# A change to a kernel

A Trainium2 kernel in raw Bass. Each change is traced through the code before it is run; then its result is given, and at the end why.

## The kernel

This version passes the check below. Parts that the changes do not touch are left out, as marked.

~~~python
import concourse.bass as bass
from concourse import mybir
from contextlib import ExitStack
def conv_attn_ssm_moe(nc, x, xT, dw1, pw1, b1, dw2, pw2, b2, gamma, w_zdt, w_xbc, conv_w, conv_b,
                      dt_bias, a_log, d_skip, gnorm_w, norm_w, w_outT, routerT, w1T, w3T, w2T, out):
    fp32, bf16, f32r = mybir.dt.float32, mybir.dt.bfloat16, mybir.dt.float32r
    ALU, ACT, AX = mybir.AluOpType, mybir.ActivationFunctionType, mybir.AxisListType
    P = 128
    TILES = x.shape[0] // P
    NT = 8
    SEQ = NT * P
    C = x.shape[1]
    H, HD, NS = 8, 32, 32
    DI = H * HD
    TAPS = 4
    LAG = 6
    ATANH = [1.0, 0.33333157962211934, 0.20012429465084794, 0.1398064909942622, 0.14087686162896493]
    E, TOP = 8, 2
# ... lines 19 to 26 stand in the diff
    PAD = TOP * TOKENS
    LN_EPS, RMS_EPS, FLT_EPS = 1e-5, 1e-5, 1.1920928955078125e-07
    ctx = ExitStack()
    with ctx:
        def sb(name, shape, dt=fp32):
            return ctx.enter_context(nc.sbuf_tensor(name, shape, dt))
# ... lines 33 to 40 left out
        trib, onesb = sb("trib", [P, P], bf16), sb("onesb", [P, P], bf16)
# ... lines 42 to 54 left out
        XT, X = sb("XT", [P, SEQ]), sb("X", [P, NT, C])
        QH, QL = sb("QH", [P, 2, SEQ], f32r), sb("QL", [P, 2, SEQ], f32r)
        V = sb("V", [P, NT, C])
        PR, PT = sb("PR", [P, SEQ]), sb("PT", [P, SEQ])
        NM, RS, RG = sb("NM", [P, NT]), sb("RS", [P, NT]), sb("RG", [P, NT])
        TA = sb("TA", [P, NT, C])
# ... lines 61 to 64 left out
        TR = sb("TR", [P, NT, C])
# ... lines 66 to 68 left out
        SX = sb("SX", [P, 2, 3, 2 * P])
# ... lines 70 to 84 left out
        ED, M = sb("ED", [P, H, P]), sb("M", [P, H, P])
        ST, STE = sb("ST", [P, DI]), sb("STE", [P, DI])
        SQ, SS = sb("SQ", [P, DI]), sb("SS", [P, 1])
        RY = sb("RY", [P, 2, 2])
        YT = sb("YT", [P, 2, P])
        T2 = sb("T2", [P, TILES, C])
# ... lines 91 to 93 left out
        XA = sb("XA", [P, TOP, NT, ROW])
# ... lines 95 to 97 left out
        LG, PB, SA = (sb(n, [P, NT, E]) for n in ("LG", "PB", "SA"))
        OHS = sb("OHS", [P, NT, E], bf16)
        PM = sb("PM", [P, TOP, NT, E])
        OH = sb("OH", [P, TOP, NT, E])
        M8 = sb("M8", [P, NT, 8])
# ... lines 103 to 120 stand in the diff
        TBI = sb("TBI", [P, 2, SLOTS + 1], mybir.dt.int32)
        W1, W3 = sb("W1", [P, E * HID]), sb("W3", [P, E * HID])
        W2 = sb("W2", [P, E, len(HC), C])
        GX = sb("GX", [P, GROUP, ROW])
# ... lines 125 to 127 left out
        WS = XBC[:].rearrange("p m t -> p (m t)")[:, 0:4 * HID].rearrange("p (a w h) -> p a w h", a=2, w=2)
        HT = V[:].rearrange("p t c -> p (t c)")[:, 0:2 * len(HC) * P].rearrange("p (a k t) -> p a k t", a=2, t=P)
# ... lines 130 to 144 stand in the diff
                S[name] = sem(name)
            return S[name]
        def upto(eng, name, base, c):
            if not isinstance(base, int):
# ... lines 149 to 154 stand in the diff
            def __init__(self, eng, name, base, c, tiles, per_tile):
                self.eng, self.sem, self.n = eng, s(name), 0
                self.start, self.total = base * per_tile + c * per_tile, tiles * per_tile
            def did(self, ins, last=False):
                self.n += 1
                assert self.n < self.total
                if last:
                    ins.then_inc(self.sem, self.total - self.n + 1)
                    self.n = self.total
                else:
                    ins.then_inc(self.sem, 1)
            def settle(self):
                self.eng.wait_ge(self.sem, self.start + self.n)
            def then(self, ins, last=False):
                self.did(ins, last)
                self.settle()
        def there(base, c):
            return not isinstance(base, int) or 0 <= base + c < TILES
        def experts_of(eng, t):
            packed = eng.value_load(TBI[0:1, 1, bass.ds(t, 1)], min_val=0, max_val=E ** DIGITS - 1)
# ... lines 175 to 182 stand in the diff
            def load(dst, src):
                sp.dma_start(dst, src).then_inc(s("loaded"), 16)
            row = lambda v, n: v.rearrange("(a n) -> a n", a=1).broadcast_to([P, n])
            sp.dma_start(XT[:], xT[0:P, :]).then_inc(s("xT_loaded"), 16)
            xtok = x.rearrange("(t p) c -> p t c", p=P)
            for h in range(2):
                half = slice(h * NT // 2, (h + 1) * NT // 2)
                sp.dma_start(X[:, half, :], xtok[:, half, :]).then_inc(s(f"x{h}_loaded"), 16)
# ... lines 191 to 196 left out
            sp.wait_ge(s("zeroed"), 1)
            load(cw[:, 0:2, :], conv_w[0:2 * P, :].rearrange("(m p) k -> p m k", p=P))
            load(cw[0:2 * NS, 2, :], conv_w[2 * P:, :])
            for m in range(3):
                part = conv_b[m * P:min((m + 1) * P, DI + 2 * NS)]
# ... lines 202 to 208 left out
            def load_expert(dst, src):
                sp.dma_start(dst, src).then_inc(s("experts_loaded"), 16)
            load_expert(W1[:].rearrange("p (e h) -> p e h", e=E), w1T.rearrange("e c h -> c e h"))
            load_expert(W3[:].rearrange("p (e h) -> p e h", e=E), w3T.rearrange("e c h -> c e h"))
# ... lines 213 to 219 stand in the diff
                sp.dma_start(XT[:], xT[n * P:n * P + P, :]).then_inc(s("xT_loaded"), 16)
            for base in range(0, TILES - NT, NT):
                load_xT(base // NT + 1)
                sp.wait_ge(s("t_ready"), base + NT // 2)
# ... lines 224 to 259 stand in the diff
            def project_q(halves):
                for h in halves:
                    mm(pX[:, 512 * h:512 * h + 512], pw1s[:], XT[:, 512 * h:512 * h + 512], start=True, stop=True).then_inc(s("q_ps"), NT // 2)
# ... lines 263 to 266 left out
            def step(base, i):
# ... lines 268 to 346 left out
                if base == 0 and i == 5:
# ... lines 348 to 350 left out
                    mm(pd[:, 256 + 2 * E:256 + 3 * E], ones[:], rT[:], start=True, stop=True, skip_group_check=True).then_inc(s("woR_ps"), 1)
# ... lines 352 to 359 left out
                if front_a:
# ... lines 361 to 363 left out
                    upto(pe, "y2_ready", base, e + 1)
                    for j in range(2):
# ... lines 366 to 376 stand in the diff
                    upto(pe, "yT_ready", base, e + 1)
                    for m in range(2):
                        last = mm(pb[:, 0:C + E], YT[:, m, :], wo[:, m, :], start=m == 0, stop=m == 1)
# ... lines 380 to 400 left out
                if front_a:
# ... lines 402 to 404 left out
                    mm(pY[:, 0:256], wx[:, 2 * P:3 * P], XNT[:], start=True, stop=True).then_inc(s("xbc2_ps"), 2)
# ... lines 406 to 434 left out
            pe.wait_ge(s("table_ready"), 1)
            def x_T(t, j):
                j, t = j % GROUP, t + j // GROUP * GROUP
                pe.wait_ge(s(f"gx{j}_loaded"), t * 4 + 16)
                nc.tensor.transpose(pa[:, 0:P], GX[:, j, 0:C], ident[:]).then_inc(s("gxt_ps"), 1)
            def hidden(n, par, between):
# ... lines 441 to 447 left out
                for k, (h0, hn) in enumerate(HC):
                    last = mm(pY[0:hn, 512 * par + P * k:512 * par + P * k + P], WS[:, par, 1, h0:h0 + hn], GXT[:, par, :], start=True, stop=True, skip_group_check=True)
                last.then_inc(s("h3_ps"), 1)
            def result(n, par, expert):
# ... lines 452 to 457 stand in the diff
            def group(t):
                experts = experts_of(pe, t)
                for j in range(GROUP):
                    def between():
                        if not (isinstance(t, int) and t + j == SLOTS - 1):
                            x_T(t, j + 1)
# ... lines 464 to 474 stand in the diff
            A = nc.scalar.activation
            for dst, src in ((pcol[:, 4:5], gamma.rearrange("(a n) -> a n", a=1).broadcast_to([P, 1])), (pcol[:, 0:1], dw1.rearrange("(p a) -> p a", a=1)), (pw1s[:], pw1), (pcol[:, 2:3], b1.rearrange("(p a) -> p a", a=1)),
                             (pcol[:, 1:2], dw2.rearrange("(p a) -> p a", a=1)), (pw2s[:], pw2)):
                act.dma_start(dst, src).then_inc(s("q_loaded"), 16)
            def take_q(base, halves):
                for h in halves:
                    q = slice(512 * h, 512 * h + 512)
                    act.wait_ge(s("q_ps"), base + NT // 2 + NT // 2 * h)
                    A(QH[:, base // NT % 2, q], pX[:, q], ACT.Identity, bias=pcol[:, 2:3]).then_inc(s("qh_ready"), NT // 2)
            def step(base, i):
# ... lines 485 to 489 left out
                if there(base, o):
                    upto(act, "pT_ps", base, o + 1)
                    upto(act, "o_ps", base, o)
                    A(PT[:], pY[:], ACT.Copy).then_inc(s("pt_act"), 1)
                if i % 2 == 0 and there(base, k):
                    upto(act, "conv_ready", base, k + 2)
                    upto(act, "sx_ready", base, k)
                    A(TH[:], CV[:], ACT.Tanh).then_inc(s("th_ready"), 2)
                if front_b:
                    for j in range(2):
                        upto(act, "z_ps", base, fb + j + 1)
                        upto(act, "sz_ready", base, fb)
                        A(TZ[:, j, :], (pb, pd)[j][:, 0:DI], ACT.Tanh).then_inc(s("tz_ready"), 1)
# ... lines 503 to 511 stand in the diff
                if front_a and base == 0:
                    upto(act, "norm_ready", base, fa + 2)
# ... lines 514 to 517 left out
                if there(base, i):
# ... lines 519 to 521 left out
                    A(PR[:], pX[:], ACT.Exp, bias=NM[:, i:i + 1], accum_out=RS[:, i:i + 1]).then_inc(s("exp_ready"), 1)
                if i % 2 == 0 and there(base, k):
                    upto(act, "sx_ready", base, k + 2)
                    A(CTP[0:NS, kpar, :], SX[NS:2 * NS, kpar, 2, :], ACT.Copy).then_inc(s("bc_ready"), 2)
                if there(base, k):
                    upto(act, "xs_ready", base, k + 1)
                    upto(act, "state_ps", base, k)
                    A(BNAT[:], pa[:, 2 * P:3 * P], ACT.Copy).then_inc(s("bnat_ready"), 1)
                    upto(act, "m_ready", base, k)
                    A(GT[:], pa[:, 3 * P:4 * P], ACT.Copy).then_inc(s("gT_ready"), 1)
# ... lines 532 to 537 left out
                if decays:
                    upto(act, "cum1", base, d + 2)
                    A(ECUM[:, dpar], CT[:, 0], ACT.Exp)
                    A(ETOT[:, dpar], CT[:, 1], ACT.Exp).then_inc(s("ecum_ready"), 2)
# ... lines 542 to 557 left out
                if decays:
# ... lines 559 to 562 left out
                    A(DEC[:, dpar], R1b[:], ACT.Exp).then_inc(s("dec_exp"), 2)
                if front_b:
# ... lines 565 to 567 left out
                    last.then_inc(s("tr_ready"), 2)
# ... lines 569 to 580 left out
                if front_a:
                    fo = (fa % NT) * P + TAPS - 1
                    upto(act, "xbc2_ps", base, fa + 2)
                    A(XBC[:, 2, fo:fo + 256], pY[:, 0:256], ACT.Copy).then_inc(s("xbc2_evac"), 2)
                    upto(act, "xbc01_ps", base, fa + 2)
                    A(XBC[:, 0:2, fo:fo + 256], pc[:].rearrange("p (m t) -> p m t", m=2), ACT.Copy).then_inc(s("xbc01_evac"), 2)
                if i == 7 and there(base, -NT):
                    upto(act, "lsub_ready", base, 0)
                    A(PB[:], LG[:], ACT.Exp).then_inc(s("pexp_ready"), NT)
                if i == 0 and there(base, 0):
                    upto(act, "v_ps", base, NT)
                    upto(act, "o_ps", base, 0)
                    A(V[:].rearrange("p j c -> p (j c)"), pX[:], ACT.Copy).then_inc(s("v_copied"), NT)
# ... lines 594 to 600 stand in the diff
                    last = A(XA[:, 0, j, 0:C], T2[:, base + j, :], ACT.Identity, bias=rs2[:, 2, j:j + 1], scale=rs2[:, 1, j:j + 1])
                last.then_inc(s("xa_ready"), len(tiles))
            take_q(0, [0, 1])
            act.wait_ge(s("loaded"), 16 * NLOAD)
            A(hrow[:, 1, :], hrow[:, 1, :], ACT.Exp).then_inc(s("a_exp"), 1)
            act.wait_ge(s("masks"), 1)
            batches(act, step)
            def rows_T(n, par):
                act.wait_ge(s("gxt_ps"), n)
                A(GXT[:, par, :], pa[:, 0:P], ACT.Copy).then_inc(s("gxt_ready"), 1)
            def weights(par, expert):
                A(WS[:, par, 0, :], W1[:, bass.ds(expert * HID, HID)], ACT.Copy).then_inc(s("w1_ready"), 1)
            def silu(n, par):
                act.wait_ge(s("h1_ps"), n)
                A(SH[:, par, :], pX[:, 512 * par:512 * par + HP3], ACT.Silu).then_inc(s("silu_ready"), 1)
            def gate(t, j):
# ... lines 617 to 619 left out
                if not (isinstance(t, int) and t == 0):
                    act.wait_ge(s(f"ye{j}_scattered"), t * 4)
                A(YE[:, j, :], (pd, pb)[j % 2][:, 0:C], ACT.Copy, scale=GATE[:, j, 0:1]).then_inc(s("ye_ready"), 1)
            def group(t):
                experts = experts_of(act, t)
                for j in range(GROUP):
                    if not (isinstance(t, int) and t + j == SLOTS - 1):
                        weights((j + 1) % 2, experts[j + 2])
                        rows_T(t + j + 2, (j + 1) % 2)
                    silu(t + j + 1, j % 2)
                    if j >= 2:
# ... lines 631 to 652 stand in the diff
            g.memset(ident[:], 0.0).then_inc(s("filled"), 1)
            g.memset(cw[:], 0.0)
# ... lines 655 to 685 left out
            g.memset(EXPERT[:], 0.0).then_inc(s("iotas"), 1)
            g.memset(ZT[:], 0.0).then_inc(s("zt_ready"), 1)
# ... lines 688 to 690 left out
            g.iota(pidx[:], [[0, 1]], base=0, channel_multiplier=1, **lazy)
            g.iota(itile[:], [[1, SLOTS]], base=0, channel_multiplier=0, **lazy)
            g.iota(TB[:, 0, 0:2 * E], [[P, 2 * E]], base=PAD, channel_multiplier=1, **lazy).then_inc(s("iotas"), 1)
# ... lines 694 to 703 stand in the diff
                if a == 0:
                    norming[base] = Steps(pool, "norm2_steps", base, -NT, NT, 2)
                steps, n = norming[base], b - a
# ... lines 707 to 717 left out
                last.then_inc(s("rstd2_ready" if b == NT else "rstd2_first"), NT)
            def step(base, i):
# ... lines 720 to 730 stand in the diff
                    if k % NT != 0:
                        upto(pool, "st_ready", base, k)
                        upto(pool, "ecum_ready", base, k + 1)
                        g.tensor_tensor(v3(STE)[0:NS], v3(ST)[0:NS], ETOT[0:NS, par, half, :, None].broadcast_to([NS, H, HD]), ALU.mult).then_inc(s("ste_ready"), 1)
# ... lines 735 to 751 left out
                if there(base, e):
# ... lines 753 to 755 left out
                    g.tensor_scalar(RY[:, 0, 0:1], SS[:], 1.0 / DI, RMS_EPS, ALU.mult, ALU.add).then_inc(s("sst_ready"), 1)
# ... lines 757 to 761 left out
                if i == 3 and there(base, -2 * NT):
                    upto(pool, "slots_ready", base, -NT)
# ... lines 764 to 772 stand in the diff
                    upto(pool, "mv_ready", base, fn + 2)
                    steps = Steps(pool, "norm_steps", base, fn, 2, 2)
                    upto(pool, "tr_ready", base, fn)
# ... lines 776 to 783 left out
                    g.tensor_tensor(st[:, (fn // 2) % 2, 5, 0:4].rearrange("p (a b) -> p a b", a=2), st[:, (fn // 2) % 2, 4, 0:4].rearrange("p (a b) -> p a b", a=2),
                                    NMN[:, (base + fn) // NT % 2, None, fn % NT:fn % NT + 2].broadcast_to([P, 2, 2]), ALU.mult).then_inc(s("norm_ready"), 2)
                if i == 7 and there(base, NT):
                    bias_x(base + NT, 0)
                if i == 3 and there(base, 0) and base > 0:
                    bias_x(base, 1)
# ... lines 790 to 797 stand in the diff
            bias_x(0, 1)
            batches(pool, step)
            def put(t, j):
# ... lines 801 to 809 stand in the diff
            tt, ts, stt = v.tensor_tensor, v.tensor_scalar, v.scalar_tensor_tensor
            def take_ql(base, halves):
                for h in halves:
                    q = slice(512 * h, 512 * h + 512)
                    dve.wait_ge(s("qh_ready"), base + NT // 2 + NT // 2 * h)
                    stt(QL[:, base // NT % 2, q], pX[:, q], pcol[:, 2:3], QH[:, base // NT % 2, q].bitcast(fp32), ALU.add, ALU.subtract).then_inc(s("q_ready"), NT // 2)
            bc = lambda a: a[:, :, None].broadcast_to([P, NT, E])
            routing = {}
            def logits(base):
                routing[base - NT] = Steps(dve, "route_steps", base, -NT, NT, 4)
# ... lines 820 to 828 left out
            def below(b):
                routing[b].settle()
                tt(LG[:], LG[:], bc(r8[:, 0, :]), ALU.subtract).then_inc(s("lsub_ready"), NT)
# ... lines 832 to 855 left out
            def one_hots(b):
                routing[b].settle()
                for c_ in range(TOP):
                    last = tt(OH[:, c_], iota8[:, None, :].broadcast_to([P, NT, E]), bc(IXF[:, :, c_]), ALU.is_equal)
                routing[b].did(last)
            def both_hot(b):
                routing[b].settle()
# ... lines 863 to 869 stand in the diff
            def not_zero(b):
                routing[b].settle()
                routing[b].did(ts(r8[:, 4, :], r8[:, 3, :], 1e-9, None, ALU.add))
# ... lines 873 to 876 left out
            def gates(b):
                routing[b].settle()
                for c_ in range(TOP):
                    last = tt(XA[:, c_, :, C], M8[:, :, c_], r8[:, 5, :], ALU.mult)
# ... lines 881 to 895 stand in the diff
                front_b = i % 2 == 0 and there(base, fb)
                decays, routes = i % 2 == 1 and there(base, d), there(base, -2 * NT)
# ... lines 898 to 906 left out
                if decays:
                    upto(dve, "cum_ps", base, d + 2)
                    upto(dve, "dec_exp", base, d)
                    tt(CT[:].rearrange("p m a h -> p (m a) h"), pc[:, 0:4 * H].rearrange("p (n h) -> p n h", h=H),
                       hrow[:, 1:2, :].broadcast_to([P, 4, H]), ALU.mult).then_inc(s("cum1"), 2)
                if there(base, i):
                    upto(dve, "s_ready", base, i + 1)
                    upto(dve, "exp_ready", base, i - NT + 1)
                    v.tensor_reduce(NM[:, i:i + 1], pX[:], AX.X, ALU.max, negate=True).then_inc(s("nm_ready"), 1)
# ... lines 916 to 920 left out
                if i % 2 == 0 and there(base, k):
                    upto(dve, "th_ready", base, k + 2)
                    stt(SX[:, par].rearrange("p a b -> p (a b)"), TH[:].rearrange("p a b -> p (a b)"), 1.0, CV[:].rearrange("p a b -> p (a b)"), ALU.add, ALU.mult).then_inc(s("sx_ready"), 2)
                if front_b:
                    for j in range(2):
                        bank = (pb, pd)[j]
# ... lines 927 to 940 left out
                if front_b:
# ... lines 942 to 944 left out
                    steps = Steps(dve, "softplus_steps", base, fb, 2, 8)
# ... lines 946 to 1061 left out
                if there(base, e):
                    t2 = T2[:, base + e, :]
# ... lines 1064 to 1084 left out
                if base == 0 and i == 4:
                    dve.wait_ge(s("woT_ps"), 1)
                    v.tensor_copy(SQ[:], pd[:, 0:256]).then_inc(s("woT_ready"), 1)
                if i in (4, 6) and there(base, NT):
                    take_ql(base + NT, [i // 6])
                if there(base, k) and k % NT != 0:
                    upto(dve, "state_ps", base, k + 1)
                    upto(dve, "y2_ready", base, k)
                    tt(v3(YO), v3(pd), b3(ECUM), ALU.mult).then_inc(s("yo_ready"), 1)
# ... lines 1094 to 1099 left out
                if there(base, k):
                    if k % NT != 0:
                        upto(dve, "ste_ready", base, k + 1)
                        tt(ST[0:NS, :], STE[0:NS, :], pd[0:NS, DI:2 * DI], ALU.add).then_inc(s("st_ready"), 1)
                    else:
# ... lines 1105 to 1110 stand in the diff
            take_ql(0, [0, 1])
            dve.wait_ge(s("loaded"), 16 * NLOAD)
            dve.wait_ge(s("consts"), 1)
            dve.wait_ge(s("a_exp"), 1)
            ts(b2b[:], b2b[:], pcol[:, 4:5], None, ALU.mult).then_inc(s("b2_scaled"), 1)
# ... lines 1116 to 1123 left out
            for m in range(2):
                last = tt(diagD[:, m, :].rearrange("p (h d) -> p h d", d=HD), ident[:].rearrange("p (h d) -> p h d", d=HD),
                          hrow[:, 2, 4 * m:4 * m + 4, None].broadcast_to([P, 4, HD]), ALU.mult)
            last.then_inc(s("setup"), 1)
# ... lines 1128 to 1161 stand in the diff
                tt(HT[:, par].rearrange("p k t -> p (k t)"), SH[:, par, :], pY[:, 512 * par:512 * par + HP3], ALU.mult).then_inc(s("hh_ready"), 1)
            def weights(par, expert):
                v.tensor_copy(WS[:, par, 1, :], W3[:, bass.ds(expert * HID, HID)]).then_inc(s("w3_ready"), 1)
            def take_gates(t, j):
                dve.wait_ge(s(f"gx{j}_loaded"), t * 4 + 16)
                if not (isinstance(t, int) and t == 0):
                    dve.wait_ge(s(f"ye{j}_scattered"), t * 4)
                v.tensor_copy(DIX[:, j, :], GX[:, j, C + 1:C + 2])
                v.tensor_copy(GATE[:, j, :], GX[:, j, C:C + 1]).then_inc(s("dix_ready"), 1)
            def group(t):
                experts = experts_of(dve, t)
                for j in range(GROUP):
                    if not (isinstance(t, int) and t + j == SLOTS - 1):
# ... lines 1175 to 1193 stand in the diff
    from concourse import mybir as _mybir
    from concourse.bass_utils import run_bass_kernel_spmd as _run
# ... lines 1196 to 1227 left out
~~~

## The check

Each version is built for the chip and then run in the instruction-level simulator with its race detector on. The run must end, and the outputs must be finite and agree with the reference within bounds. A version can fail by a data race, a semaphore race, a deadlock, NaN or inf, wrong values, a read of memory that it has not written, or a refusal by the build. The simulator fills memory that was never written with NaN and refuses most reads of bytes that still belong to an earlier tile.

## Change 1, to the kernel above

~~~diff
--- before.py
+++ after.py
@@ -19,8 +19,14 @@
     HID = w1T.shape[2]
     HC = [(P * k, min(P, HID - P * k)) for k in range(-(-HID // P))]
     TOKENS = TILES * P
-    REGION = TOKENS + P
-    SLOTS = TOP * TILES + E
+    SPLIT = 6
+    PARTS = (SPLIT * NT, TILES - SPLIT * NT)
+    REGION = [tiles * P + P for tiles in PARTS]
+    FIRST_ROW = [0, E * REGION[0] + E * P]
+    COUNT = [TOP * tiles + E for tiles in PARTS]
+    FIRST_SLOT = [0, COUNT[0]]
+    SLOTS = sum(COUNT)
+    ROWS = FIRST_ROW[1] + E * REGION[1] + E * P
     ROW = C + 2
     GROUP = 4
     DIGITS = GROUP + 2
@@ -103,18 +109,18 @@
         IX = sb("IX", [P, NT, 8], mybir.dt.uint32)
         IXF = sb("IXF", [P, NT, TOP])
         r8 = sb("r8", [P, 6, NT])
-        OFF = sb("OFF", [P, E])
-        iota8, ebase = sb("iota8", [P, E]), sb("ebase", [P, E])
+        OFF, OFFE = sb("OFF", [P, E]), sb("OFFE", [P, E])
+        iota8, ebase = sb("iota8", [P, E]), sb("ebase", [P, 2, E])
         TOK = sb("TOK", [P, NT])
         SLF = sb("SLF", [P, TOP, NT])
         SL = sb("SL", [P, TOP, NT], mybir.dt.uint32)
         ZT = XA[:].rearrange("p a t c -> p (a t) c")
-        ZI = sb("ZI", [P, E], mybir.dt.uint32)
+        ZI = sb("ZI", [P, 2, E], mybir.dt.uint32)
         pidx = sb("pidx", [P, 1])
         NTE, CTE = sb("NTE", [P, E]), sb("CTE", [P, E])
         NTI = sb("NTI", [P, E], mybir.dt.int32)
         itile = sb("itile", [P, SLOTS])
-        GE = SX[:].rearrange("p a m t -> p (a m t)")[:, 0:SLOTS * E].rearrange("p (t e) -> p t e", e=E)
+        GE = [a[:, 0:n * E].rearrange("p (t e) -> p t e", e=E) for a, n in zip((TA[:].rearrange("p t c -> p (t c)"), SX[:].rearrange("p a m t -> p (a m t)")), COUNT)]
         TB = sb("TB", [P, 3, SLOTS])
         EXPERT = sb("EXPERT", [P, SLOTS + DIGITS])
         DIGS = sb("DIGS", [P, SLOTS + 1])
@@ -130,15 +136,17 @@
         YE = sb("YE", [P, GROUP, C])
         DIX = sb("DIX", [P, GROUP, 1], mybir.dt.uint32)
         GATE = sb("GATE", [P, GROUP, 1])
-        xg = nc.dram_tensor("rows_by_expert", [E * REGION + E * P, ROW], fp32, kind="Internal").ap()
+        xg = nc.dram_tensor("rows_by_expert", [ROWS, ROW], fp32, kind="Internal").ap()
         zt = nc.dram_tensor("padding_rows", [E * P, ROW], fp32, kind="Internal").ap()
         yg = nc.dram_tensor("results_by_choice", [PAD + 2 * E * P, C], fp32, kind="Internal").ap()
         pX, pY = ps("pX", [P, 2 * 512]), ps("pY", [P, 2 * 512])
         pa, pb, pc, pd = (ps(n, [P, 512]) for n in ("pa", "pb", "pc", "pd"))
         S = {}
         wide = lambda a, k: a[:, k * SEQ:(k + 1) * SEQ]
+        rows_ = XA[:].rearrange("p a t c -> p (a t c)")
         heads = lambda a: a[:].rearrange("p h t -> p (h t)")
-        Y01 = [[PR[:], PT[:]], [heads(ED), heads(M)], [wide(W1, 0), wide(W1, 1)], [wide(W3, 0), wide(W3, 1)]]
+        Y01 = [[PR[:], PT[:]], [heads(ED), heads(M)], [TR[:].rearrange("p t c -> p (t c)"), X[:].rearrange("p t c -> p (t c)")],
+               [rows_[:, 0:SEQ], rows_[:, SEQ:2 * SEQ]]]
         Y01 = [[a.rearrange("p (t c) -> p t c", c=C) for a in two] for two in Y01]
         def s(name):
             if name not in S:
@@ -149,6 +157,9 @@
                 eng.wait_ge(s(name), base + c)
             elif base + c > 0:
                 eng.wait_ge(s(name), min(base + c, TILES))
+        def rows_written(c_, b):
+            n = b // NT + 1
+            return (s(f"scattered{c_}"), 16 * NT * n) if n <= SPLIT else (s(f"late{c_}"), 16 * NT * (n - SPLIT))
         def apart(eng):
             eng.sem_inc(s("apart"), 1)
         class Steps:
@@ -175,8 +186,24 @@
             return [packed // E ** j % E for j in range(DIGITS)]
         block = ctx.enter_context(nc.Block())
         def batches(eng, step):
-            for i in range(TILES + 2 * NT - 1):
+            for i in range(TILES + NT):
                 step(i // NT * NT, i % NT)
+        PIECES = {1: 0, 2: 1, 3: 2, 4: 3}
+        LATE_ROWS = {g: (2 * (g - 5), 2 * (g - 5) + 1) for g in range(5, 5 + NT)}
+        TABLE = {6: 0, 7: 1, 8: 2}
+        LEAD, TURN = 13, FIRST_SLOT[1] // GROUP - 1
+        GROUPS = SLOTS // GROUP
+        ADDS = {TURN + 5 + b: b for b in range(SPLIT)}
+        HALF = NT * C // 2
+        def slot_groups(eng, group, between):
+            for g in range(LEAD):
+                group(g * GROUP)
+                between(g)
+            with eng.Fori(LEAD * GROUP, (TURN - 1) * GROUP + 1, GROUP) as t:
+                group(t)
+            for g in range(TURN, GROUPS):
+                group(g * GROUP)
+                between(g)
         NLOAD = 1 + 4 + 2 + 3 + 3 + 2 + 1 + 1
         @block.sync
         def _(sp):
@@ -213,7 +240,9 @@
             for k, (h0, hn) in enumerate(HC):
                 load_expert(W2[0:hn, :, k, :], w2T[:, h0:h0 + hn, :].rearrange("e h c -> h e c"))
             sp.wait_ge(s("zt_ready"), 2)
-            sp.dma_start(xg[E * REGION:, :].rearrange("(t p) c -> p t c", p=P), ZT[:, E:, :]).then_inc(s("zt_saved"), 16)
+            for p_ in range(2):
+                last = FIRST_ROW[p_] + E * REGION[p_]
+                sp.dma_start(xg[last:last + E * P, :].rearrange("(t p) c -> p t c", p=P), ZT[:, E:, :]).then_inc(s("zt_saved"), 16)
             sp.dma_start(zt.rearrange("(t p) c -> p t c", p=P), ZT[:, 0:E, :]).then_inc(s("zt_saved"), 16)
             def load_xT(n):
                 sp.wait_ge(s("v_ps"), n * NT)
@@ -224,36 +253,55 @@
                 sp.dma_start(X[:, 0:NT // 2, :], xtok[:, base + NT:base + NT + NT // 2, :]).then_inc(s("x0_loaded"), 16)
                 sp.wait_ge(s("t_ready"), base + NT)
                 sp.dma_start(X[:, NT // 2:, :], xtok[:, base + NT + NT // 2:base + 2 * NT, :]).then_inc(s("x1_loaded"), 16)
-            sp.wait_ge(s("zt_saved"), 32)
-            sp.wait_ge(s("zi_ready"), 1)
-            for x_ in range(E):
-                row = sp.value_load(ZI[0:1, x_:x_ + 1], min_val=x_ * REGION, max_val=x_ * REGION + TOKENS)
-                sp.dma_start(xg[bass.ds(row, P), :], zt[x_ * P:x_ * P + P, :]).then_inc(s("filled_up"), 16)
-            sp.wait_ge(s("table_ready"), 1)
-            for c_ in range(TOP):
-                sp.wait_ge(s(f"scattered{c_}"), 16 * TILES)
-            sp.wait_ge(s("filled_up"), 16 * E)
+            def fill_up(p_):
+                sp.wait_ge(s("zi_ready"), p_ + 1)
+                for x_ in range(E):
+                    first = FIRST_ROW[p_] + x_ * REGION[p_]
+                    row = sp.value_load(ZI[0:1, p_, x_:x_ + 1], min_val=first, max_val=first + REGION[p_] - P)
+                    sp.dma_start(xg[bass.ds(row, P), :], zt[x_ * P:x_ * P + P, :]).then_inc(s("filled_up"), 16)
+                sp.wait_ge(s("table_ready"), p_ + 1)
+                for c_ in range(TOP):
+                    sp.wait_ge(*rows_written(c_, (SPLIT - 1) * NT if p_ == 0 else TILES - NT))
+                sp.wait_ge(s("filled_up"), 16 * E * (p_ + 1))
             def fetch(t, j):
-                row = sp.value_load(TBI[0:1, 0, bass.ds(t + j, 1)], min_val=0, max_val=E * REGION + (E - 1) * P)
+                row = sp.value_load(TBI[0:1, 0, bass.ds(t + j, 1)], min_val=0, max_val=ROWS - P)
                 if not (isinstance(t, int) and t == 0):
                     sp.wait_ge(s("gxt_ps"), t + j + 1 - GROUP)
                     sp.wait_ge(s("dix_ready"), t + j + 1 - GROUP)
                 sp.dma_start(GX[:, j, :], xg[bass.ds(row, P), :]).then_inc(s(f"gx{j}_loaded"), 16)
-            for j in range(GROUP):
-                fetch(0, j)
-            with sp.Fori(GROUP, SLOTS - GROUP + 1, GROUP) as t:
+            def fetches(t):
                 for j in range(GROUP):
                     fetch(t, j)
-            for j in range(GROUP):
-                sp.wait_ge(s(f"ye{j}_scattered"), 16 // GROUP * SLOTS)
-            def y_load(b):
+            def results_written(slots):
+                for j in range(GROUP):
+                    sp.wait_ge(s(f"ye{j}_scattered"), 16 // GROUP * slots)
+            def y_load(b, h):
                 for c_ in range(TOP):
-                    src = yg[bass.ds(b * NT * P + c_ * TOKENS, NT * P), :].rearrange("(t p) c -> p t c", p=P)
-                    sp.dma_start(Y01[b % len(Y01)][c_], src).then_inc(s(f"y{b % len(Y01)}_loaded"), 16)
-            for b in range(TILES // NT):
-                if b >= len(Y01):
-                    sp.wait_ge(s("added"), b + 1 - len(Y01))
-                y_load(b)
+                    first = b * NT * P + h * NT // 2 * P + c_ * TOKENS
+                    src = yg[first:first + NT // 2 * P, :].rearrange("(t p) c -> p t c", p=P)
+                    sp.dma_start(Y01[b % len(Y01)][c_][:, h * NT // 2:(h + 1) * NT // 2, :], src).then_inc(s(f"y{b % len(Y01)}_loaded"), 16)
+            sp.wait_ge(s("zt_saved"), 48)
+            fill_up(0)
+            fetches(0)
+            with sp.Fori(GROUP, (LEAD + 2) * GROUP + 1, GROUP) as t:
+                fetches(t)
+            fill_up(1)
+            with sp.Fori((LEAD + 3) * GROUP, (TURN + 2) * GROUP + 1, GROUP) as t:
+                fetches(t)
+            results_written(COUNT[0])
+            for g in range(TURN + 3, GROUPS):
+                fetches(g * GROUP)
+                b = g - (TURN + 3)
+                if b < SPLIT:
+                    if b >= len(Y01):
+                        sp.wait_ge(s("added"), 2 * (b + 1 - len(Y01)))
+                    for h in range(2):
+                        y_load(b, h)
+            results_written(SLOTS)
+            for b in range(SPLIT, TILES // NT):
+                sp.wait_ge(s("added"), 2 * (b + 1 - len(Y01)))
+                for h in range(2):
+                    y_load(b, h)
         @block.tensor
         def _(pe):
             mm = nc.tensor.matmul
@@ -366,11 +414,13 @@
                         last = nc.tensor.transpose(pc[:, P * j:P * j + P], XN[:, j, :], ident[:])
                     last.then_inc(s("xnT_ps"), 2)
                 if i == 2 and there(base, -2 * NT):
+                    bank = pb if base < TILES + NT else pc
+                    upto(pe, "y2_ready", base, e)
                     upto(pe, "onehot_ready", base, -NT)
                     upto(pe, "yT_ready", base, e + 1)
-                    mm(pb[:, 2 * P + 2 * E:2 * P + 2 * E + NT * E], trib[:], OHS[:].rearrange("p a b -> p (a b)"), start=True, stop=False, skip_group_check=True)
+                    mm(bank[:, 2 * P + 2 * E:2 * P + 2 * E + NT * E], trib[:], OHS[:].rearrange("p a b -> p (a b)"), start=True, stop=False, skip_group_check=True)
                     for j in range(NT):
-                        later = pb[:, 2 * P + E * j + 3 * E:2 * P + E * NT + 3 * E].rearrange("p (a b) -> p a b", b=E)
+                        later = bank[:, 2 * P + E * j + 3 * E:2 * P + E * NT + 3 * E].rearrange("p (a b) -> p a b", b=E)
                         last = mm(later, onesb[:], OHS[:, j:j + 1, :].broadcast_to([P, NT - j, E]), start=False, stop=True, skip_group_check=True)
                     last.then_inc(s("places_ps"), NT)
                 if there(base, e):
@@ -452,6 +502,10 @@
                 pe.wait_ge(s("hh_ready"), n)
                 if not isinstance(n, int) or n > 2:
                     pe.wait_ge(s("ye_ready"), n - 2)
+                else:
+                    pe.wait_ge(s("st_ready"), TILES)
+                    pe.wait_ge(s("yo_ready"), TILES)
+                    pe.wait_ge(s("t2_ready"), TILES)
                 for k, (h0, hn) in enumerate(HC):
                     last = mm((pd, pb)[par][:, 0:C], HT[0:hn, par, k, :], W2[0:hn, bass.ds(expert, 1), k, :], start=k == 0, stop=k == len(HC) - 1)
                 last.then_inc(s("y_ps"), 1)
@@ -464,11 +518,15 @@
                     hidden(t + j + 1, j % 2, between)
                     if not (isinstance(t, int) and t + j == 0):
                         result(t + j, (j - 1) % 2, experts[j])
+            def between(g):
+                if g in PIECES:
+                    step(TILES + NT, PIECES[g])
+                if g == TURN - 1:
+                    pe.wait_ge(s("table_ready"), 2)
+            for name in ("gT_ready", "t_ready", "bnat_ready", "expD_ready", "nm_ready", "xdt_ready"):
+                pe.wait_ge(s(name), TILES)
             x_T(0, 0)
-            group(0)
-            with pe.Fori(GROUP, SLOTS - 2 * GROUP + 1, GROUP) as t:
-                group(t)
-            group(SLOTS - GROUP)
+            slot_groups(pe, group, between)
             result(SLOTS, 1, experts_of(pe, SLOTS)[0])
         @block.scalar
         def _(act):
@@ -503,9 +561,9 @@
                 if i == 7 and there(base, -NT):
                     upto(act, "rstd2_first", base, 0)
                     if base == NT:
-                        act.wait_ge(s("zt_saved"), 32)
+                        act.wait_ge(s("zt_saved"), 48)
                     else:
-                        act.wait_ge(s("scattered0"), base * 16 - 16 * NT)
+                        act.wait_ge(*rows_written(0, base - 2 * NT))
                     normed(base - NT, [0, 1, 2])
                 if i == 1 and there(base, -2 * NT):
                     normed(base - 2 * NT, [3, 4, 5])
@@ -594,7 +652,7 @@
                 if i == 2 and there(base, -2 * NT):
                     upto(act, "xa_ready", base, -NT)
                     if base > 2 * NT:
-                        act.wait_ge(s("scattered1"), base * 16 - 32 * NT)
+                        act.wait_ge(*rows_written(1, base - 3 * NT))
                     A(XA[:, 1, :, 0:C], XA[:, 0, :, 0:C], ACT.Copy).then_inc(s("xa_copied"), NT)
             def normed(base, tiles):
                 for j in tiles:
@@ -631,22 +689,31 @@
                         gate(t, j - 2)
                     elif not (isinstance(t, int) and t == 0):
                         gate(t - GROUP, GROUP + j - 2)
-            A(SS[:], SS[:], ACT.Silu)
+            A(SQ[:, 0:1], SQ[:, 0:1], ACT.Silu)
             act.wait_ge(s("experts_loaded"), 16 * 5)
             act.wait_ge(s("table_ready"), 1)
             weights(0, experts_of(act, 0)[1])
             rows_T(1, 0)
-            group(0)
-            with act.Fori(GROUP, SLOTS - 2 * GROUP + 1, GROUP) as t:
-                group(t)
-            group(SLOTS - GROUP)
+            def store(b, h):
+                tiles = slice(b * NT + h * NT // 2, b * NT + (h + 1) * NT // 2)
+                act.dma_start(out.rearrange("(t p) c -> p t c", p=P)[:, tiles, :], T2[:, tiles, :]).then_inc(s("stored"), 16)
+            def between(g):
+                if g in PIECES:
+                    step(TILES + NT, PIECES[g])
+                if g == TURN - 1:
+                    act.wait_ge(s("table_ready"), 2)
+                if g - 1 in ADDS:
+                    act.wait_ge(s("added"), 2 * ADDS[g - 1] + 2)
+                    for h in range(2):
+                        store(ADDS[g - 1], h)
+            slot_groups(act, group, between)
             for j in (2, 1):
                 gate(SLOTS - GROUP, GROUP - j)
-            for b in range(TILES // NT):
-                tiles = slice(b * NT, b * NT + NT)
-                act.wait_ge(s("added"), b + 1)
-                act.dma_start(out.rearrange("(t p) c -> p t c", p=P)[:, tiles, :], T2[:, tiles, :]).then_inc(s("stored"), 16)
-            act.wait_ge(s("stored"), 16 * (TILES // NT))
+            for b in range(GROUPS - TURN - 6, TILES // NT):
+                for h in range(2):
+                    act.wait_ge(s("added"), 2 * b + h + 1)
+                    store(b, h)
+            act.wait_ge(s("stored"), 16 * 2 * (TILES // NT))
         @block.gpsimd
         def _(pool):
             g = nc.gpsimd
@@ -694,10 +761,13 @@
             pool.wait_ge(s("iotas"), 2)
             pool.wait_ge(s("zt_ready"), 1)
             g.tensor_copy(ZT[:, :, C + 1], TB[:, 0, 0:2 * E]).then_inc(s("zt_ready"), 1)
-            g.tensor_scalar(ebase[:], iota8[:], float(REGION), -1.0, ALU.mult, ALU.add).then_inc(s("iotas"), 1)
+            for p_ in range(2):
+                last = g.tensor_scalar(ebase[:, p_], iota8[:], float(REGION[p_]), float(FIRST_ROW[p_] - 1), ALU.mult, ALU.add)
+            last.then_inc(s("iotas"), 1)
             pool.wait_ge(s("iotas"), 3)
-            g.tensor_copy(OFF[:], ebase[:]).then_inc(s("iotas"), 1)
+            g.tensor_copy(OFF[:], ebase[:, 0]).then_inc(s("iotas"), 1)
             SPREAD = {(3, 3): (0, 1), (4, 2): (2, 3), (5, 2): (4, 5, 6, 7), (7, 2): (8, 9, 10), (0, 2): (11, 12), (1, 2): (13, 14, 15)}
+            LATE = {(3, 3): (0, 1), (4, 2): (2, 3), (5, 2): (4, 5, 6, 7, 8), (6, 3): (9, 10, 11, 12), (7, 2): (13, 14, 15)}
             norming = {}
             def norm_for_experts(base, a, b):
                 upto(pool, "mv2_ready", base, b - NT)
@@ -720,11 +790,11 @@
                 o, k, e = i - 1, i - LAG, i - LAG - 1
                 fn = i - 2
                 par, half = (k // 2) % 2, k % 2
-                last_scatter = isinstance(base, int) and base == TILES + NT
+                b = base - (2 if i > 2 else 3) * NT
                 def scatters(place):
-                    if there(base, -2 * NT if i > 2 else -3 * NT) and not (last_scatter and i > 2):
-                        for j in SPREAD.get((i, place), ()):
-                            scatter_rows(j)
+                    if b >= 0 and (b < TILES - 2 * NT or i > 2) and b < TILES - NT:
+                        for j in (SPREAD if b < TILES - 2 * NT else LATE).get((i, place), ()):
+                            scatter_rows(b, j)
                 if there(base, k):
                     b3 = lambda t: t[:, par, half, :, None].broadcast_to([P, H, HD])
                     v3 = lambda t: t[:, 0:DI].rearrange("p (h d) -> p h d", h=H)
@@ -764,9 +834,6 @@
                     upto(pool, "xb_ready", base, -NT)
                     upto(pool, "xa_copied", base, -NT)
                     apart(pool)
-                    if last_scatter:
-                        for j in range(2 * NT):
-                            scatter_rows(j)
                 scatters(3)
                 if i % 2 == 0 and there(base, fn):
                     mean, var = MV[:, fn % NT:fn % NT + 2, 0], MV[:, fn % NT:fn % NT + 2, 1]
@@ -790,8 +857,8 @@
             def bias_x(base, h):
                 pool.wait_ge(s(f"x{h}_loaded"), 2 * base + 16)
                 g.tensor_tensor(X[:, 4 * h:4 * h + 4, :], X[:, 4 * h:4 * h + 4, :], b2b[:, None, :].broadcast_to([P, 4, C]), ALU.add).then_inc(s("x_biased"), 4)
-            def scatter_rows(j):
-                g.indirect_dma_start(xg, bass.IndirectOffsetOnAxis(ap=SL[:, j // NT, j % NT:j % NT + 1], axis=0), XA[:, j // NT, j % NT, :], None).then_inc(s(f"scattered{j // NT}"), 16)
+            def scatter_rows(b, j):
+                g.indirect_dma_start(xg, bass.IndirectOffsetOnAxis(ap=SL[:, j // NT, j % NT:j % NT + 1], axis=0), XA[:, j // NT, j % NT, :], None).then_inc(rows_written(j // NT, b)[0], 16)
             pool.wait_ge(s("loaded"), 16 * NLOAD)
             pool.wait_ge(s("b2_scaled"), 1)
             bias_x(0, 0)
@@ -801,9 +868,15 @@
                 pool.wait_ge(s("ye_ready"), t + j + 1)
                 apart(pool)
                 g.indirect_dma_start(yg, bass.IndirectOffsetOnAxis(ap=DIX[:, j, :], axis=0), YE[:, j, :], None).then_inc(s(f"ye{j}_scattered"), 16)
-            with pool.Fori(0, SLOTS - GROUP + 1, GROUP) as t:
+            def group(t):
                 for j in range(GROUP):
                     put(t, j)
+            def between(g):
+                if g in PIECES:
+                    step(TILES + NT, PIECES[g])
+                for j in LATE_ROWS.get(g, ()):
+                    scatter_rows(TILES - NT, j)
+            slot_groups(pool, group, between)
         @block.vector
         def _(dve):
             v = nc.vector
@@ -863,7 +936,7 @@
                 tt(OHS[:], OH[:, 0], OH[:, 1], ALU.add).then_inc(s("onehot_ready"), NT)
             def both_best(b):
                 if b > 0:
-                    dve.wait_ge(s("scattered1"), b * 16)
+                    dve.wait_ge(*rows_written(1, b - NT))
                 v.tensor_copy(XA[:, 0, :, C + 1], TOK[:])
                 ts(XA[:, 1, :, C + 1], TOK[:], float(TOKENS), None, ALU.add)
                 routing[b].did(tt(r8[:, 3, :], M8[:, :, 0], M8[:, :, 1], ALU.add))
@@ -881,15 +954,63 @@
                 last.then_inc(s("xb_ready"), NT)
             def places(b):
                 upto(dve, "places_ps", b, NT)
-                routing[b].did(tt(SA[:], pb[:, 2 * P + 2 * E:2 * P + 2 * E + NT * E].rearrange("p (a b) -> p a b", b=E), OFF[:, None, :].broadcast_to([P, NT, E]), ALU.add))
+                bank = pb if b < TILES - NT else pc
+                routing[b].did(tt(SA[:], bank[:, 2 * P + 2 * E:2 * P + 2 * E + NT * E].rearrange("p (a b) -> p a b", b=E), OFF[:, None, :].broadcast_to([P, NT, E]), ALU.add))
             def next_places(b):
                 routing[b].settle()
-                tt(OFF[:], pb[:, 2 * P + 2 * E + NT * E:2 * P + 3 * E + NT * E], OFF[:], ALU.add)
+                bank = pb if b < TILES - NT else pc
+                tt(OFF[:], bank[:, 2 * P + 2 * E + NT * E:2 * P + 3 * E + NT * E], OFF[:], ALU.add)
+            def keep_offsets():
+                v.tensor_copy(OFFE[:], OFF[:]).then_inc(s("off_kept"), 1)
+            def second_offsets():
+                dve.wait_ge(s("off_kept"), 1)
+                v.tensor_copy(OFF[:], ebase[:, 1])
             def rows(b):
                 routing[b].settle()
                 routing[b].then(tt(PM[:], OH[:], SA[:, None, :, :].broadcast_to([P, TOP, NT, E]), ALU.mult))
                 routing[b].then(v.tensor_reduce(SLF[:], PM[:], AX.X, ALU.add), True)
                 v.tensor_copy(SL[:], SLF[:]).then_inc(s("slots_ready"), NT)
+            tables = {}
+            def table_counts(p_):
+                tables[p_] = Steps(dve, "table_steps", p_, 0, 1, 64)
+                then, kept = tables[p_].then, (OFFE, OFF)[p_]
+                if p_ == 1:
+                    dve.wait_ge(s("route_steps"), 4 * TILES)
+                    dve.wait_ge(s("slots_ready"), TILES)
+                then(ts(NTE[:], kept[:], pidx[:, 0:1], 1.0, ALU.add, ALU.add))
+                then(tt(CTE[:], kept[:], ebase[:, p_], ALU.subtract))
+                v.tensor_copy(ZI[:, p_], NTE[:]).then_inc(s("zi_ready"), 1)
+                dve.wait_ge(s("zi_ready"), p_ + 1)
+                then(ts(NTE[:], CTE[:], 1.0 / P, (P - 1) / P - 63.5 / P, ALU.mult, ALU.add))
+                then(v.tensor_copy(NTI[:], NTE[:]))
+                then(v.tensor_copy(NTE[:], NTI[:]))
+                then(v.tensor_copy(CTE[:, 0:1], NTE[:, 0:1]))
+                for x_ in range(1, E):
+                    then(tt(CTE[:, x_:x_ + 1], CTE[:, x_ - 1:x_], NTE[:, x_:x_ + 1], ALU.add))
+            def table_slots(p_):
+                then, n = tables[p_].then, COUNT[p_]
+                by = lambda a: a[:, None, :].broadcast_to([P, n, E])
+                done, tile, own = TB[:, 0, 0:n], TB[:, 1, 0:n], itile[:, 0:n]
+                upto(dve, "tr_ready", TILES, 0)
+                upto(dve, "ydiag_ps", TILES, 0)
+                then(tt(GE[p_][:], own[:, :, None].broadcast_to([P, n, E]), by(CTE), ALU.is_ge))
+                then(v.tensor_reduce(done, GE[p_][:], AX.X, ALU.add))
+                then(tt(GE[p_][:], GE[p_][:], by(NTE), ALU.mult))
+                then(v.tensor_reduce(tile, GE[p_][:], AX.X, ALU.add))
+                then(tt(tile, own, tile, ALU.subtract))
+            def table_experts(p_):
+                then, n, first = tables[p_].then, COUNT[p_], FIRST_SLOT[p_]
+                done, tile, row = (TB[:, k, 0:n] for k in range(3))
+                then(ts(tile, tile, float(P), float(FIRST_ROW[p_]), ALU.mult, ALU.add))
+                then(stt(row, done, float(REGION[p_]), tile, ALU.mult, ALU.add))
+                then(ts(EXPERT[:, 1 + first:1 + first + n], done, float(E - 1), None, ALU.min))
+                a, z = (0, TURN * GROUP) if p_ == 0 else (TURN * GROUP, SLOTS + 1)
+                then(v.tensor_copy(DIGS[:, a:z], EXPERT[:, DIGITS - 1 + a:DIGITS - 1 + z]))
+                for j in range(DIGITS - 2, -1, -1):
+                    then(stt(DIGS[:, a:z], DIGS[:, a:z], float(E), EXPERT[:, j + a:j + z], ALU.mult, ALU.add))
+                v.tensor_copy(TBI[:, 0, first:first + n], row)
+                then(v.tensor_copy(TBI[:, 1, a:z], DIGS[:, a:z]), True)
+                v.nop().then_inc(s("table_ready"), 1)
             def step(base, i):
                 o, k, e, d = i - 1, i - LAG, i - LAG - 1, i - 5
                 fa, fb = i - 3, i - 4
@@ -1105,6 +1226,16 @@
                         upto(dve, "state_ps", base, k + 1)
                         v.tensor_copy(ST[0:NS, :], pd[0:NS, DI:2 * DI]).then_inc(s("st_ready"), 1)
                         v.nop().then_inc(s("yo_ready"), 1)
+                if base == (SPLIT + 1) * NT and i == 3:
+                    keep_offsets()
+                if base == (SPLIT + 1) * NT and i == 4:
+                    second_offsets()
+                if base == TILES and i == 4:
+                    table_counts(0)
+                if base == TILES and i == 5:
+                    table_slots(0)
+                if base == TILES and i == 6:
+                    table_experts(0)
             dve.wait_ge(s("q_loaded"), 16 * 6)
             ts(pw1s[:], pw1s[:], pcol[:, 0:1], None, ALU.mult)
             ts(pw2s[:], pw2s[:], pcol[:, 1:2], pcol[:, 4:5], ALU.mult, ALU.mult).then_inc(s("q_setup"), 1)
@@ -1128,34 +1259,6 @@
             dve.wait_ge(s("setup"), 1)
             dve.wait_ge(s("iotas"), 4)
             batches(dve, step)
-            steps = Steps(dve, "table_steps", 0, 0, 1, 64)
-            then = steps.then
-            dve.wait_ge(s("route_steps"), 4 * TILES)
-            dve.wait_ge(s("slots_ready"), TILES)
-            then(ts(NTE[:], OFF[:], pidx[:, 0:1], 1.0, ALU.add, ALU.add))
-            then(tt(CTE[:], OFF[:], ebase[:], ALU.subtract))
-            v.tensor_copy(ZI[:], NTE[:]).then_inc(s("zi_ready"), 1)
-            dve.wait_ge(s("zi_ready"), 1)
-            then(ts(NTE[:], CTE[:], 1.0 / P, (P - 1) / P - 63.5 / P, ALU.mult, ALU.add))
-            then(v.tensor_copy(NTI[:], NTE[:]))
-            then(v.tensor_copy(NTE[:], NTI[:]))
-            then(v.tensor_copy(CTE[:, 0:1], NTE[:, 0:1]))
-            for x_ in range(1, E):
-                then(tt(CTE[:, x_:x_ + 1], CTE[:, x_ - 1:x_], NTE[:, x_:x_ + 1], ALU.add))
-            by = lambda a: a[:, None, :].broadcast_to([P, SLOTS, E])
-            then(tt(GE[:], itile[:, :, None].broadcast_to([P, SLOTS, E]), by(CTE), ALU.is_ge))
-            then(v.tensor_reduce(TB[:, 0, :], GE[:], AX.X, ALU.add))
-            then(tt(GE[:], GE[:], by(NTE), ALU.mult))
-            then(v.tensor_reduce(TB[:, 1, :], GE[:], AX.X, ALU.add))
-            then(tt(TB[:, 1, :], itile[:], TB[:, 1, :], ALU.subtract))
-            then(ts(TB[:, 1, :], TB[:, 1, :], float(P), None, ALU.mult))
-            then(stt(TB[:, 2, :], TB[:, 0, :], float(REGION), TB[:, 1, :], ALU.mult, ALU.add))
-            then(ts(EXPERT[:, 1:1 + SLOTS], TB[:, 0, :], float(E - 1), None, ALU.min))
-            then(v.tensor_copy(DIGS[:], EXPERT[:, DIGITS - 1:DIGITS + SLOTS]))
-            for j in range(DIGITS - 2, -1, -1):
-                then(stt(DIGS[:], DIGS[:], float(E), EXPERT[:, j:j + SLOTS + 1], ALU.mult, ALU.add))
-            v.tensor_copy(TBI[:, 0, 0:SLOTS], TB[:, 2, :])
-            v.tensor_copy(TBI[:, 1, :], DIGS[:]).then_inc(s("table_ready"), 1)
             def gated(n, par):
                 dve.wait_ge(s("silu_ready"), n)
                 dve.wait_ge(s("h3_ps"), n)
@@ -1175,19 +1278,38 @@
                         weights((j + 1) % 2, experts[j + 2])
                     gated(t + j + 1, j % 2)
                     take_gates(t, j)
+                    if isinstance(t, int) and t // GROUP in ADDS:
+                        add(ADDS[t // GROUP], j)
             dve.wait_ge(s("experts_loaded"), 16 * 5)
             dve.wait_ge(s("table_ready"), 1)
             weights(0, experts_of(dve, 0)[1])
-            group(0)
-            with dve.Fori(GROUP, SLOTS - 2 * GROUP + 1, GROUP) as t:
-                group(t)
-            group(SLOTS - GROUP)
-            for b in range(TILES // NT):
-                dve.wait_ge(s(f"y{b % len(Y01)}_loaded"), 16 * TOP * (b // len(Y01) + 1))
-                tiles = T2[:, b * NT:b * NT + NT, :]
-                tt(Y01[b % len(Y01)][0], Y01[b % len(Y01)][0], Y01[b % len(Y01)][1], ALU.add).then_inc(s("y_added"), 1)
-                dve.wait_ge(s("y_added"), b + 1)
-                tt(tiles, tiles, Y01[b % len(Y01)][0], ALU.add).then_inc(s("added"), 1)
+            def add(b, part):
+                y0, y1 = (Y01[b % len(Y01)][c_].rearrange("p t c -> p (t c)") for c_ in range(TOP))
+                t2 = T2[:, b * NT:b * NT + NT, :].rearrange("p t c -> p (t c)")
+                h = part % 2
+                cols = slice(h * HALF, h * HALF + HALF)
+                if part < 2:
+                    dve.wait_ge(s(f"y{b % len(Y01)}_loaded"), 16 * TOP * (2 * (b // len(Y01)) + h + 1))
+                    tt(y0[:, cols], y0[:, cols], y1[:, cols], ALU.add).then_inc(s("y_added"), 1)
+                else:
+                    dve.wait_ge(s("y_added"), 2 * b + h + 1)
+                    tt(t2[:, cols], t2[:, cols], y0[:, cols], ALU.add).then_inc(s("added"), 1)
+            def between(g):
+                if g in PIECES:
+                    step(TILES + NT, PIECES[g])
+                if TABLE.get(g) == 0:
+                    table_counts(1)
+                if TABLE.get(g) == 1:
+                    table_slots(1)
+                if TABLE.get(g) == 2:
+                    table_experts(1)
+                if g == TURN - 1:
+                    dve.wait_ge(s("table_ready"), 2)
+            slot_groups(dve, group, between)
+            for b in range(SPLIT, TILES // NT):
+                for h in range(2):
+                    add(b, h)
+                    add(b, h + 2)
 def kernel(**inputs):
     import numpy as _np
     import concourse.bacc as _bacc
~~~

### Trace

1. The diff, hunk by hunk.
 - Constants: `SPLIT`, `PARTS`, `REGION`, `COUNT`, `FIRST_SLOT`, `ROWS`.
 - SBUF: `OFFE`; `ebase` and `ZI` gain a part axis; `GE` now lies on `TA` and `SX`.
 - DRAM `xg` has `ROWS` rows; `Y01` moves from `W1`/`W3` to `TR`/`X` and `XA`.
 - `rows_written` splits `scattered{c}` from `late{c}`; `batches` is shortened; `slot_groups` is new.
 - SP: `fill_up(p_)`, fetch loops, `y_load(b, h)` in halves on `y{n}_loaded`.
 - PE: places of the last batch go to `pc`; extra waits; pieces between groups.
 - ACT: waits through `rows_written`; Silu preload on `SQ`; stores in halves.
 - Pool: `LATE` and `LATE_ROWS` scatters.
 - DVE: offsets kept, tables in two parts, `add(b, part)`.

2. Constants. `TILES` comes from an input shape that is not printed; 64 serves as the working value. Then `PARTS = (48, 16)`, `COUNT = [104, 40]`, `SLOTS = 144`, `TURN = 25`, `GROUPS = 36`, and `ADDS` is {30:0, ..., 35:5}. `GE[0]` needs 832 columns of `TA` (8 * C, 1024 for C = 128) and `GE[1]` needs 320 of 1536. `XA` has 2080 columns against the 2048 taken for `Y01[3]`. All fit.

3. Loops. `slot_groups` runs g = 0..12, then `Fori(52, 97, 4)` for g = 13..24, then 25..35, so each group runs once. But is `if g == TURN - 1` ever true? `between` is called for 0..12 and 25..35 and never for 24, so the `table_ready` 2 waits on PE, ACT and DVE are never emitted. Does PE then read `TBI[.., 1, 100]` early? DVE writes columns 100..144 in `table_experts(1)` at g = 8 and settles on `table_steps` before continuing. PE later waits on `hh_ready`, which DVE increments in groups after that, and ACT waits on PE's `gxt_ps` and `h1_ps`. The order exists without the dead wait.

4. Table contents. Part 0 fills `EXPERT` 1..104 and `DIGS[0:100]`, whose top digit reads index 104 at most. Part 1 fills 105..144 and `DIGS[100:145]`, reading up to index 149 of 150, zeroed by Pool. `Steps` for p_ = 1 starts at 64 after part 0 has ended with exactly 64. Consistent.

5. Offsets. At base 56, i = 3, `keep_offsets` copies `OFF` after batch 40, and `second_offsets` waits `off_kept` before overwriting it. The calls of `next_places` and `rows` are left out; if `rows` follows, its settled steps cover the write of `OFF`. `table_counts(0)` comes after that wait. No fault is visible.

6. Scatters. For base 64, b = 48 takes `LATE`: 2 + 2 + 5 + 4 + 3 = 16 rows. For b = 56, `LATE_ROWS` issues 2 rows in each of g = 5..12, again 16. `late{c}` reaches 128 and 256. ACT waits `late0` 128 at base 64, i = 7, after rows 0..7 were issued by i = 5. `late1` 128 is waited at base 72, i = 2, after (7, 2). The `scattered{c}` total is 768 at batch 40, so the wait in `fill_up(0)` has no later increment on that name. The split of names holds.

7. Can the pieces deadlock? Pool finishes group g only after ACT gates its last two slots in group g + 1, so an ACT piece may depend only on an earlier Pool piece. ACT `normed` at i = 1 depends on `rstd2_first`, whose calling step is left out. Pool at i = 3 waits for `xa_copied` from ACT's i = 2, which is earlier. No cycle can be shown from the printed lines. SP fetches g = 1..15 before `fill_up(1)`, while part 1 is ready after g = 12, so SP does not starve the groups.

8. PSUM. For b = 56 PE writes and DVE reads `pc`, by matching conditions (base 72, b 56). The expert groups use `pa`, `pb`, `pd`, `pX`, `pY`, so `pc` meets none of them. The first `result` calls wait on `st_ready`, `yo_ready`, `t2_ready` at `TILES`.

9. `y_load` and `add`. For b < 6 SP runs `for h in range(2): y_load(b, h)`. Each call issues two DMAs (c_ = 0, 1), each `.then_inc(s(f"y{b % len(Y01)}_loaded"), 16)`. So four DMAs are issued one after another on one semaphore with no wait between them, 64 in all. Does DVE wait for all? `add(b, 0)` waits `16 * TOP * (2 * (b // 4) + h + 1)`: for b = 0, h = 0 this is 32. The full first half is 32, but the second half's DMAs add to the same count while the first's are in flight.

10. Does anything hold back the second half? Between `y_load(b, 0)` and `y_load(b, 1)` there is only the Python loop; both sit on the SP queue. The Trainium skill's DMA page says that completion is not FIFO per issuing engine, that each engine's completion adds 1, and that with two DMAs in flight on one semaphore a wait on the earlier total can pass before the earlier DMA has landed. So 32 can be made of, say, 28 from h = 0 and 4 from h = 1. With no other wait that covers the first half's loads, `tt(y0[:, cols], y0[:, cols], y1[:, cols], ALU.add)` would then read columns whose load is unfinished.

11. Middle and last trips. For b = 4, SP waits `added` 2 first, and `add(4, 0)` waits 96 out of 128: same shape. For b = 6, 7 the tail repeats it. `add(b, 1)` waits 64 or 128, the full count, which is sound, but it comes after part 0. No later wait repairs the first one.

12. Are there other partial counts? `zt_saved` is waited at its full 48. `filled_up` is waited at 128 before part 1 issues. `ye{j}_scattered` 416 is safe: ACT waits for it before refilling `YE[:, j]` for group 26. `gx{j}` is split by j. Only `y{n}_loaded` is waited part-way with later increments that nothing orders after the counted ones.

13. Forecast. The place met first is the wait for 32 on `y0_loaded` in DVE group 30, which increments of either half can meet. It follows from the issue pattern and needs no unlucky value, so a race detector should report it as a semaphore race; the unordered read of `Y01` is its consequence. The remaining doubt is whether the detector treats DMAs of one queue as ordered, which the skill denies for the chip.

Verdict before the run: it fails with a semaphore race (chance of passing: 22 in 100).

### Result

The version failed with a semaphore race.

~~~text
SemaphoreRace: DVE (I-26003) waits for semaphore $129 y2_loaded >= 96, which can be met by SP (I-1160) (incremented it to 80), SP (I-1161) (incremented it to 96) and also by SP (I-1162) (incremented it to 112), SP (I-1163) (incremented it to 128): on hardware the wait may pass after either.
~~~

## Trying a fix

Steps 9 to 11 found this fault. The message shows it at `add(6, 0)`: DVE waits for `y2_loaded` >= 96, where 80 and 96 come from `y_load(6, 0)`, and 112 and 128 from `y_load(6, 1)`. Each half needs its own count.

~~~diff
--- before.py
+++ after.py
@@ -280,5 +280,5 @@
                     first = b * NT * P + h * NT // 2 * P + c_ * TOKENS
                     src = yg[first:first + NT // 2 * P, :].rearrange("(t p) c -> p t c", p=P)
-                    sp.dma_start(Y01[b % len(Y01)][c_][:, h * NT // 2:(h + 1) * NT // 2, :], src).then_inc(s(f"y{b % len(Y01)}_loaded"), 16)
+                    sp.dma_start(Y01[b % len(Y01)][c_][:, h * NT // 2:(h + 1) * NT // 2, :], src).then_inc(s(f"y{b % len(Y01)}_{h}_loaded"), 16)
             sp.wait_ge(s("zt_saved"), 48)
             fill_up(0)
@@ -1290,5 +1290,5 @@
                 cols = slice(h * HALF, h * HALF + HALF)
                 if part < 2:
-                    dve.wait_ge(s(f"y{b % len(Y01)}_loaded"), 16 * TOP * (2 * (b // len(Y01)) + h + 1))
+                    dve.wait_ge(s(f"y{b % len(Y01)}_{h}_loaded"), 16 * TOP * (b // len(Y01) + 1))
                     tt(y0[:, cols], y0[:, cols], y1[:, cols], ALU.add).then_inc(s("y_added"), 1)
                 else:
~~~

Each half now has one semaphore per buffer, waited at 32 and then 64, the full total issued so far. The next load of a buffer follows SP's wait on `added`, which DVE raises after its own waits, so no later increment can fill a count. The patch adds four semaphores; the total in use is not printed, and of the 256 on the core some are reserved. The main doubt is a fault in a left-out part that the first message hid. Chance of passing: 82 in 100.

The patched version passed the check.

The run confirms that one semaphore per buffer and half clears the semaphore race, and that the four added names fit; the patched version was not run on a chip. The patch cures the fault. DVE can still add the first half before the second has landed, so the change's split is kept; the cost is four semaphores. The doubt about a fault in a left-out part did not come true under this check.

## Why change 1 failed

The rule that decides the case is on the Trainium skill's DMA page: completions add up per engine and are not FIFO per issuing engine, so with two DMAs in flight on a semaphore and neither ordered after the other, a wait for less than their full count does not by itself show that the data of the earlier one has landed. DVE could add stale columns of `Y01`. By that page the result could be wrong on a chip too.

The kernel before the change waited for a batch's full count, 32 per use, and SP reloaded a buffer only after `added`.

The trace in hindsight. The cause is the forecast one; steps 9 and 10 decided it, and step 11 reached b = 6. Step 13 is false in "The place met first is the wait for 32 on `y0_loaded` in DVE group 30": the message names a wait in the closing loop after `slot_groups`. Why the same pattern at b = 0 to 5 was not the one reported is not shown. The result settles the doubt in step 13 for this case: the detector does not treat the completion increments of these DMAs of one queue as ordered. Steps 5 and 7 rested partly on left-out lines, and step 2 on an assumed `TILES` of 64; a wait for b = 6 fits it.

To carry over. When a change splits a DMA load into parts that are waited for separately, check that no later part's DMA can add to the same semaphore before the earlier wait has passed, unless that addition is ordered after the increments that the wait counts, or another wait that the engine has already passed covers those increments. Standing on one queue does not order it so.
